# A change to a kernel

A Trainium2 kernel in raw Bass. Each change is traced through the code before it is run; then its result is given, and at the end why.

## The inputs

From the reference program:

~~~python
kernel_name = 'mk_adaln_d1_jaxref_r8_a32c88'
~~~

The reference program's inputs, by name, type and shape:

~~~text
L0_attn_hidden_states: float32 [4, 512, 512]
L0_attn_Wq: float32 [4096, 512]
L0_attn_Wkr: float32 [512, 512]
L0_attn_Wdk: float32 [512, 512]
L0_attn_Wupk: float32 [512, 512]
L0_attn_Wupv: float32 [1024, 512]
L0_attn_Wo: float32 [512, 4096]
L0_ffn_router_weight: float32 [64, 512]
L0_ffn_router_bias: float32 [64]
L0_ffn_expert_bias: float32 [64, 512]
L0_c: float32 [4, 512]
L0_wmod: float32 [512, 3072]
~~~

## The kernel

This version passes the check below. Parts that the changes do not touch are left out, as marked.

~~~python
from contextlib import ExitStack
import numpy as np
import concourse.bass as bass
from concourse import mybir
F32 = mybir.dt.float32
F32R = mybir.dt.float32r
ALU = mybir.AluOpType
ACT = mybir.ActivationFunctionType
P = 128
BATCH, SEQ, HID = 4, 512, 512
HEADS, KV, HD = 32, 8, 128
GROUP = HEADS // KV
LOW = 64
ROPE_HALF = 32
EXPERTS = 64
CH = HID // P
QT = SEQ // P
TILES = BATCH * QT
UNITS = KV * BATCH
ALL = UNITS * GROUP
# ... lines 21 to 25 left out
KVC = NOPE + HD
CAUSAL = P * QT * (QT + 1) // 2
# ... lines 28 to 35 left out
FIRST_PARTS = [2 if c == "wk" else 1 for c in FIRST_CHUNKS]
FIRST = len(FIRST_CHUNKS)
SUB = 32
SUBS = P // SUB
BY_PE = ALL - 1
PAIRS = (ALL - 2) // 2
UPPER, LOWER = (2, 3), (0, 1)
TILE_ORDER = UPPER + LOWER
# ... lines 44 to 48 left out
KEY_OFFSET = {0: 0, 1: 512, 3: 896, 2: 1024}
T_PARTS = [("s3", [0]), ("s2", [1, 3]), ("pv", [2])]
# ... lines 51 to 64 left out
def passes(a, b):
    return [(a[0], b[1]), (a[1], b[0]), (a[0], b[0])]
# ... lines 67 to 72 left out
def chunk_landed(g, i):
    parts = [2 if c == "wk" else 1 for c in CHUNKS]
    per = sum(parts[j] for j in range(i % 2, len(CHUNKS), 2))
    first = sum(FIRST_PARTS[j] for j in range(i % 2, FIRST, 2))
    local = sum(parts[j] for j in range(i % 2, i + 1, 2))
    return g * (16 * per) + 16 * (first + local)
def first_landed(i):
    return 16 * sum(FIRST_PARTS[j] for j in range(i % 2, i + 1, 2))
def part_range(n):
    keys = T_PARTS[n][1]
    return KEY_OFFSET[keys[0]], sum((QT - kb) * P for kb in keys)
# ... lines 84 to 93 left out
def build(nc, A, out):
    ctx = ExitStack()
    with ctx:
# ... lines 97 to 129 left out
        for ws, n, size in ((PT_end, "PT_end", CAUSAL), (OT_end, "OT_end", SEQ), (OT_late, "OT_late", SEQ)):
            for p in ("hi", "lo"):
                ws.append(under_w.take(f"{n}_{p}", [P, size], F32R))
# ... lines 133 to 139 left out
        PT = [PT_hi, whole.take("PT_lo", [P, 2 * CAUSAL], F32R)]
        blocks_at = whole.at
        blocks = whole.take("blocks", [P, CAUSAL])
        blocks_v = blocks[:].rearrange("p (j s a) -> p s j a", j=SUBS, a=SUB)
# ... lines 144 to 183 left out
        for i, (lo_at, hi_at) in enumerate(((after2.at, after2.at + 4 * HID), (fourth[1], fourth[2]))):
# ... lines 185 to 191 left out
        for tiles in (gate1, shift2, scale2):
# ... lines 193 to 206 left out
        wup_hi = [r.take(f"wup_hi{i}", [P, CH, 2 * KVC], F32R)
                  for i, r in enumerate((early, Region(hi_start + SHARED * hT_bytes)))]
# ... lines 209 to 219 left out
        c_silu = under_blocks.take("c_silu", [P, CH, SUB])
# ... lines 221 to 235 left out
        wmod = [Region(at + 2 * hT_bytes).take(f"wmod{j}", [P, CH, HID]) for j, at in enumerate((hi_start, lo_start))]
# ... lines 237 to 240 left out
        bank = {n: ctx.enter_context(nc.psum_tensor(f"bank_{n}", [P, 512], F32))
# ... lines 242 to 249 left out
        v_raw = kv_raw[:].rearrange("p (i k a) -> p k i a", i=SUBS, a=SUB)
        v_parts = [w[:].rearrange("p k (i a) -> p k i a", a=SUB) for w in v]
        blocks_d = [nc.dram_tensor(f"blocks{i}", [P, CAUSAL], F32).ap() for i in range(2)]
        mod_d = nc.dram_tensor("mod_scratch", [6, BATCH, HID], F32).ap()
# ... lines 254 to 271 left out
        def heads_out(t):
            return [w[:] for w in (OT_late if moved(t) else OT_end)]
        def place_of(t):
            return slice(t % 2 * CAUSAL, (t % 2 + 1) * CAUSAL)
        def parts_of(t):
            return [w[:, place_of(t)] for w in PT] if t < ALL - 2 else [w[:] for w in (PT_late if moved(t) else PT_end)]
        def raw_of(t):
            if t == 2 * PAIRS - 2:
                return PT_first_raw[:]
            return PT_raw[:, place_of(t)] if t < ALL - 2 else PT_late_raw[:]
        def pair_done(p, tiles):
            return 2 * p + (1 if (tiles == UPPER) == (p < PAIRS - 1) else 2)
        LAST_PARTS = [(ALL - 1, LOWER), (ALL - 1, UPPER), (ALL - 2, LOWER), (ALL - 2, UPPER)]
        def head_done(t, tiles):
            return 2 * PAIRS + LAST_PARTS.index((t, tiles)) + 1
        def OT_of(p, tiles):
            return OT_upper if (p, tiles) in ((PAIRS - 2, LOWER), (PAIRS - 1, UPPER)) else OT
        def pair_bank(p, tiles):
            return bank[{(0, LOWER): "o0", (PAIRS - 1, UPPER): "s1"}.get((p, tiles), "pv")]
        def last_bank(t, tiles):
            return bank["s2" if moved(t) else "s3" if tiles == LOWER else "s1"]
        def last_queries(ap, t, tiles):
            if moved(t):
                return ap.rearrange("p (i q a) -> p i q a", i=SUBS, a=SUB)[:, :, tiles[0]:tiles[-1] + 1]
            return ap[:, tiles[0] * P:(tiles[-1] + 1) * P]
        def last_in_order(ap, t, tiles):
            if moved(t):
                return ap.rearrange("p (q i a) -> p i q a", i=SUBS, a=SUB)[:, :, tiles[0]:tiles[-1] + 1]
            return ap[:, tiles[0] * P:(tiles[-1] + 1) * P]
        def pair_queries(ap):
            return ap.rearrange("p (i q a) -> p i q a", q=2, a=SUB)
        def pair_in_order(ap):
            return ap.rearrange("p (q i a) -> p i q a", q=2, a=SUB)
# ... lines 305 to 310 left out
        def moved(t):
            return t < BY_PE
# ... lines 313 to 351 left out
        dve_tp, pool_t = sem("dve_tp"), sem("pool_t")
        dve_t = sem("dve_t")
        pe_s, pe_qp, pe_pv, pe_upper = sem("pe_s"), sem("pe_qp"), sem("pe_pv"), sem("pe_upper")
        act_t, act_exp, act_norm, act_q, act_o = (sem("act_t"), sem("act_exp"), sem("act_norm"), sem("act_q"),
                                                  sem("act_o"))
        dve_s, dve_low, dve_ri, dve_r, dve_o = (sem("dve_s"), sem("dve_low"), sem("dve_ri"), sem("dve_r"),
                                                sem("dve_o"))
        pool_a, pool_q = sem("pool_a"), sem("pool_q")
        pe_t, act_e, dve_e = sem("pe_t"), sem("act_e"), sem("dve_e")
# ... lines 361 to 376 left out
        def reader(name):
# ... lines 378 to 383 left out
            return pe_pv, lambda u: GROUP * u + int(name[2]) // 2 * 2 + 3
# ... lines 385 to 403 left out
        def tensor_program(pe):
            def modulation(j):
# ... lines 406 to 408 left out
                for c in range(CH):
                    if j == 0:
                        pe.wait_ge(d_wmod0[c], 16)
                    for k in range(CH):
                        mm = pe.matmul(bank[f"o{j}"][k * SUB:(k + 1) * SUB, 0:P], c_silu[:, c, :],
                                       wmod[j][:, c, k * P:(k + 1) * P], start=(c == 0), stop=(c == CH - 1))
                mm.then_inc(pe_mod, 1)
            def late_modulation(j):
                pe.wait_ge(d_wmod[j], 16 * CH)
                for c in range(CH):
                    for k in range(CH):
                        mm = pe.matmul(bank["s1"][k * SUB:k * SUB + BATCH, 0:P], c_keep[:, c, :],
                                       wmod_late[:, c, k * P:(k + 1) * P], start=(c == 0), stop=(c == CH - 1))
                mm.then_inc(pe_mod, 1)
            def transpose_modulation():
                pe.wait_ge(dve_mod, MOD_DONE[1])
                pe.wait_ge(d_ident, 16)
                for j in range(2):
                    mm = pe.transpose(bank["pv"][:, j * P:(j + 1) * P], modrow[:, j, :], ident[:])
                mm.then_inc(pe_modT, 1)
            def transpose_h(n):
# ... lines 430 to 440 left out
                for j in range(QT):
                    mm = pe.transpose(h_bank(n)[:, j * P:(j + 1) * P], y[:, QT * b + j, c * P:(c + 1) * P], ident[:])
                mm.then_inc(pe_xt, 1)
            def combine(i):
# ... lines 445 to 450 left out
                for m in range(CH):
                    if i == 0:
                        pe.wait_ge(split_lo, m + 2)
                    for k, (down, up) in enumerate(passes(wdk, (wup_hi[n % 2], wup_lo[n % 2]))):
                        mm = pe.matmul(ps[:, 0:2 * KVC], down[:, m, c * P:(c + 1) * P], up[:, m, :],
                                       start=(m == 0 and k == 0), stop=(m == CH - 1 and k == 2))
                mm.then_inc(pe_comb, 1)
# ... lines 458 to 466 left out
            def q_proj(t):
# ... lines 468 to 477 left out
                for c in range(CH):
                    for n, (w, x) in enumerate(passes(wq, hT)):
                        mm = pe.matmul(q_bank(t)[:], w[:, h, c, :], x[:, b * CH + c, :],
                                       start=(c == 0 and n == 0), stop=(c == CH - 1 and n == 2))
                mm.then_inc(pe_qp, 1)
            def k_proj(u):
                if u > 1:
                    pe.wait_ge(dve_s, score_read(GROUP * (u - 1) + 2, 2))
                if u == 1:
                    pe.wait_ge(act_comb, COMBINED - 1)
                if u == SHARED - 1:
                    pe.wait_ge(pool_h, SHARED * CH)
                if u == AGAIN:
                    pe.wait_ge(pool_h, BATCH * CH)
                wait_weights(u, "wk")
                b = place(u)[1]
                for c in range(CH):
                    for n, (w, x) in enumerate(passes(wk, hT)):
                        mm = pe.matmul(k_bank(u)[:], w[:, c, :], x[:, b * CH + c, :],
                                       start=(c == 0 and n == 0), stop=(c == CH - 1 and n == 2))
                mm.then_inc(pe_k, 1)
            def v_proj(u):
                if u == 1:
                    pe.wait_ge(act_comb, COMBINED)
                else:
                    pe.wait_ge(dve_kr, u + 1)
                if u > 1:
                    pe.wait_ge(dve_s, score_read(GROUP * u, 2))
                wait_weights(u, "wv")
                b = place(u)[1]
                for c in range(CH):
                    for n, (w, x) in enumerate(passes(wv, hT)):
                        mm = pe.matmul(v_bank(u)[:], w[:, c, :], x[:, b * CH + c, :],
                                       start=(c == 0 and n == 0), stop=(c == CH - 1 and n == 2))
                mm.then_inc(pe_v, 1)
            def scores(t, tiles, before=None, now=None):
                if tiles[0] == tile_order(t)[0]:
                    pe.wait_ge(pool_q, t + 1)
                    if t % GROUP == 0:
                        pe.wait_ge(pool_k, t // GROUP + 1)
                    if t > 0:
                        pe.wait_ge(dve_s, score_read(t - 1, 0))
                    if t > 5:
                        pe.wait_ge(dve_r, min(t + 2, ALL))
                u, h = t // GROUP, t % GROUP
                for qt in tiles:
                    if qt == 2 and h == 3 and 0 < u < LAST_UNIT:
                        pe.wait_ge(dve_kr, u + 2)
                    if qt == 2 and h == 1 and u > 1:
                        pe.wait_ge(dve_vt, u + 1)
                    if before is not None and logits_bank(t - 2) == f"s{qt}":
                        tile_waits((bias, before - 2), last=EARLY_TILES - 1)
                    if qt == 1 and t - 2 in MOD_STEPS:
                        pe.wait_ge(dve_mod, MOD_READ[MOD_STEPS[t - 2]])
                    if qt == 1 and before is not None:
                        tile_waits((h2T_copy, before - 1), last=EARLY_TILES - 1)
                    if qt == 1 and now is not None:
                        tile_waits((wT_copy, now - 4), last=EARLY_TILES - 1)
                    q_hi, q_lo = (q[:, qt * P:(qt + 1) * P] for q in qT[t % 2])
                    keys = (qt + 1) * P
                    if qt == 0:
                        pe.matmul(both_bank, q_hi, kT_both[:, :, 0:keys], start=True, stop=False)
                        mm = pe.matmul(score_bank[qt], q_lo, kT[0][:, 0:keys], start=False, stop=True)
                    else:
                        for n, (q, k) in enumerate(passes((q_hi, q_lo), kT)):
                            mm = pe.matmul(score_bank[qt], q, k[:, 0:keys], start=(n == 0), stop=(n == 2))
                    mm.then_inc(pe_s, 1)
            def transpose_part(t, n):
                name, keys = T_PARTS[n]
                start = KEY_OFFSET[keys[0]]
                if n == 0:
                    pe.wait_ge(act_norm, 2 * t + 1)
                if name == "pv":
                    pe.wait_ge(dve_o, pair_done(PAIRS - 1, LOWER))
                for kb in keys:
                    for qt in reversed(range(kb, QT)):
                        if n == 0 and qt == 1:
                            pe.wait_ge(act_norm, 2 * t + 2)
                        o = KEY_OFFSET[kb] - start + (qt - kb) * P
                        mm = pe.transpose(bank[name][:, o:o + P], row(t, qt)[:, kb * P:(kb + 1) * P], ident[:])
                mm.then_inc(pe_t, 1)
            def low_parts(t):
                return 2 * t if t < 2 * PAIRS - 1 else 2 * (t - 1)
# ... lines 561 to 586 stand in the diff
                ps = p_part[:].rearrange("p (i k) -> p i k", i=2 * SUBS)
                for kb in range(tiles[-1] + 1):
                    first = max(kb, tiles[0])
                    at = KEY_OFFSET[kb] // SUBS + (first - kb) * SUB
                    size = (tiles[-1] + 1 - first) * SUB
                    mm = pe.matmul(to[:, :, (first - tiles[0]) * SUB:], v_part[:, kb, :], ps[:, :, at:at + size],
                                   start=(start and kb == 0), stop=(stop and kb == tiles[-1]))
                return mm
            def values_last_pair():
                p = PAIRS - 1
                pe.wait_ge(act_t, 2 * (2 * PAIRS))
                pe.wait_ge(dve_o, pair_done(p, LOWER) - 1)
                pair_products(p, LOWER, 1, True, False)
                pair_products(p, LOWER, 2, False, False)
                pe.wait_ge(dve_s, score_read(ALL - 1, 0))
                pair_products(p, UPPER, 1, True, False)
                pair_products(p, UPPER, 2, False, False)
                pe.wait_ge(dve_t, 4)
                pe.wait_ge(pool_t, low_parts(2 * p))
                for tiles in (LOWER, UPPER):
                    pair_products(p, tiles, 0, False, True).then_inc(pe_pv, 1)
            def out_pair(p, tiles, some=None):
                u = 2 * p // GROUP
                heads = [2 * p % GROUP, 2 * p % GROUP + 1]
                pe.wait_ge(dve_o, pair_done(p, tiles))
                for h in heads:
                    wait_weights(u, f"wo{h}")
                if p == 0:
                    if 2 in (some or tiles):
                        pe.wait_ge(act_h, BATCH * CH)
                    if 3 in (some or tiles):
                        pe.wait_ge(dve_r, 7)
                    elif tiles == LOWER:
                        pe.wait_ge(dve_vt, 2)
                for j in some or tiles:
                    if heads[0] == 0 and 0 < u < LAST_UNIT:
                        pe.wait_ge(dve_y, added(u - 1, j))
                    for h in heads:
                        o_at = (2 * (j - tiles[0]) + h % 2) * P
                        for n, (o, w) in enumerate(passes(OT_of(p, tiles), wo)):
                            mm = pe.matmul(bank[f"o{j}"][:], o[:, o_at:o_at + P], w[:, h, :],
                                           start=(u < LAST_UNIT and h == 0 and n == 0),
                                           stop=(u < LAST_UNIT - 1 and h == GROUP - 1 and n == 2))
                    if heads[1] == GROUP - 1:
# ... lines 631 to 659 stand in the diff
                wait_weights(LAST_UNIT, f"wo{h}")
                for n, (o, w) in enumerate(passes(heads_out(t), wo)):
                    mm = pe.matmul(bank[f"o{j}"][:], o[:, j * P:(j + 1) * P], w[:, h, :],
                                   start=False, stop=(t == ALL - 2 and n == 2))
                if t == ALL - 2:
                    mm.then_inc(pe_op, 1)
            def ffn_transpose(i, ps):
                if 0 <= i < TILES:
                    pe.wait_ge(normed, i + 1)
                    for c in range(CH):
                        mm = pe.transpose(bank[ps][:, c * P:(c + 1) * P], normal_of(i)[:, c * P:(c + 1) * P], ident[:])
                    mm.then_inc(transposed, 1)
            def ffn_logits(i, ps):
                if 0 <= i < TILES:
                    pe.wait_ge(h2T_copy, i + 1)
                    pe.wait_ge(d_router, 32)
                    for c in range(CH):
                        mm = pe.matmul(bank[ps][:, 0:EXPERTS], h2T(i)[:, c * P:(c + 1) * P], router[:, c, :],
                                       start=(c == 0), stop=(c == CH - 1))
                    mm.then_inc(logits_done, 1)
            def ffn_weights_T(i, ps):
                if 0 <= i < TILES:
                    pe.wait_ge(w_lo, i + 1)
                    pe.transpose(bank[ps][:, 0:P], weight[i % W_RING][:].bitcast(F32), ident[:]).then_inc(wT, 1)
            def ffn_rows(i, ps):
                pe.wait_ge(h2T_copy, i + 1)
                pe.wait_ge(diagonals, 1)
                pe.wait_ge(dve_y, added(LAST_UNIT, i - EARLY_TILES))
                for c in range(CH):
                    at = slice(c * P, (c + 1) * P)
                    pe.matmul(bank[ps][:, at], h2T(i)[:, at], diagonal[:, c, :], start=(c == 0), stop=False)
            def ffn_mix(i, ps):
                if 0 <= i < TILES:
                    pe.wait_ge(wT_copy, i + 1)
                    if i % QT == 0:
                        pe.wait_ge(e_lo, i // QT + 1)
                    hi, lo = experts[i // QT % 2]
                    pe.matmul(bank[ps][:], weightT[i % W_RING][:], lo[:], start=(i < EARLY_TILES), stop=False)
                    pe.matmul(bank[ps][:], weightT[i % W_RING][:], hi[:], start=False, stop=True).then_inc(mix_done, 1)
            def tile_waits(*pairs, last=TILES - 1):
                for s, i in pairs:
                    if i >= 0:
                        pe.wait_ge(s, min(i, last) + 1)
            def step(t):
                u, h, n, before = t // GROUP, t % GROUP, ffn_tile(t), ffn_tile(t - 1)
                scores(t + 1, tile_order(t + 1), before, n)
                if h % 2 == 1 and t > 1:
                    values_pair(t // 2 - 1, LOWER)
                if 2 < t < ALL - 3:
                    q_proj(t + 3)
                if h == 1 and 0 < u < LAST_UNIT:
                    k_proj(u + 1)
                if h == 3 and 0 < u < LAST_UNIT:
                    v_proj(u + 1)
                if h % 2 == 1 and t > 1:
                    out_pair(t // 2 - 1, UPPER)
                if t in MOD_STEPS:
                    pe.wait_ge(dve_s, score_read(t + 1, 0))
                    late_modulation(MOD_STEPS[t])
                if n is not None:
                    pe.wait_ge(dve_s, score_read(t + 1, 0))
                    ffn_mix(early(n - 4), "s1")
                    ffn_logits(early(n - 2), logits_bank(t))
                if h % 2 == 0 and t > 2:
                    out_pair(t // 2 - 2, LOWER)
                if n is not None:
                    tile_waits((mixed, n - 4), last=EARLY_TILES - 1)
                    ffn_transpose(early(n - 1), "s1")
                if h % 2 == 0 and t > 0:
                    if t < ALL - 2:
                        values_pair(t // 2 - 1, UPPER)
                    else:
                        values_last_pair()
                if before is not None:
                    pe.wait_ge(dve_s, score_read(t + 1, 0))
                    ffn_weights_T(early(before - 3), "s1")
            combine(0)
            combine(1)
            combine(2)
            modulation(0)
            combine(3)
            modulation(1)
            transpose_h(0)
            transpose_h(1)
            transpose_modulation()
            combine(4)
            combine(5)
            transpose_h(2)
            combine(6)
            transpose_h(3)
            combine(7)
            combine(8)
            transpose_h(4)
            transpose_h(5)
            combine(9)
            pe.wait_ge(pool_h, CH)
            k_proj(0)
            transpose_h(6)
            pe.wait_ge(pool_h, CH)
            pe.wait_ge(dve_pro, MODT)
            q_proj(0)
            transpose_h(7)
            combine(10)
            q_proj(1)
            combine(11)
            pe.wait_ge(act_comb, SOON)
            pe.wait_ge(dve_h, 2 * CH)
            scores(0, QUERY_ORDER)
            q_proj(2)
            combine(12)
            scores(1, QUERY_ORDER)
            combine(13)
            q_proj(3)
            combine(14)
            pe.wait_ge(pool_h, CH)
            v_proj(0)
            scores(2, QUERY_ORDER)
            transpose_h(8)
            combine(15)
            transpose_h(9)
            transpose_h(10)
            pe.wait_ge(pool_h, 2 * CH)
            q_proj(4)
            transpose_h(11)
            transpose_h(12)
            pe.wait_ge(pool_h, 2 * CH)
            k_proj(1)
            transpose_h(13)
            scores(3, QUERY_ORDER)
# ... lines 789 to 796 stand in the diff
            out_pair(0, UPPER, [2])
            scores(5, tile_order(5))
            out_pair(0, UPPER, [3])
            q_proj(7)
            out_pair(0, LOWER)
            values_pair(1, UPPER)
            for t in range(5, BY_PE):
                step(t)
            for n in range(len(T_PARTS)):
                transpose_part(BY_PE, n)
            out_pair(PAIRS - 1, LOWER)
            values_last(ALL - 1, LOWER)
            values_last(ALL - 1, UPPER)
            values_last(ALL - 2, LOWER)
            for t in (ALL - 1, ALL - 2):
                for j in LOWER:
                    out_last(t, j)
            values_last(ALL - 2, UPPER)
            a, b, c, d = range(EARLY_TILES, TILES)
            out_pair(PAIRS - 1, UPPER, [2])
            ffn_transpose(a, "pv")
            out_last(ALL - 1, 2)
            out_last(ALL - 2, 2)
            ffn_logits(a, "s1")
            out_pair(PAIRS - 1, UPPER, [3])
            ffn_transpose(b, "s3")
            out_last(ALL - 1, 3)
            out_last(ALL - 2, 3)
            ffn_logits(b, "s2")
            ffn_transpose(c, "pv")
            tile_waits((bias, a))
            ffn_weights_T(a, "s1")
            ffn_rows(a, "o0")
            ffn_mix(a, "o0")
            ffn_logits(c, "s3")
            tile_waits((bias, b))
            ffn_transpose(d, "s2")
            ffn_rows(b, "o1")
            ffn_weights_T(b, "pv")
            ffn_logits(d, "s1")
            ffn_mix(b, "o1")
            ffn_rows(c, "o2")
            tile_waits((bias, c))
            ffn_weights_T(c, "s3")
            ffn_mix(c, "o2")
            ffn_rows(d, "o3")
            tile_waits((bias, d))
            ffn_weights_T(d, "s1")
            ffn_mix(d, "o3")
        def scalar_program(act):
            def split_down():
                for m in range(CH):
                    act.wait_ge(d_wdk[m], 16)
                    act.activation(wdk[0][:, m, :], wdk_in[:, m, :], ACT.Copy).then_inc(split_w, 1)
            def split_up(n):
                act.wait_ge(d_wup[n % 2], 16 * (n // 2 + 1))
                if n > 1:
                    act.wait_ge(pe_comb, CH * (n - 1))
                act.activation(wup_hi[n % 2][:], wup_in[n % 2][:], ACT.Copy).then_inc(split_w, 1)
            def combine(i):
                act.wait_ge(pe_comb, i + 1)
                if i >= 4:
                    act.wait_ge(d_wc[i % 4], 16 * (i // 4))
                act.activation(wc_out[i % 4][:], bank[COMBINE_BANKS[i]][:, 0:2 * KVC], ACT.Copy).then_inc(act_comb, 1)
            def normalise_x(b):
                act.wait_ge(pool_ln, 4 * (b + 1))
                for j in range(QT):
                    i = QT * b + j
                    m = act.activation(y[:, i, :], y[:, i, :], ACT.Identity, bias=shift_x[:, i:i + 1], scale=rstd[:, i:i + 1])
                m.then_inc(act_xn, 1)
            def split_h(n):
                act.wait_ge(dve_h, n + 1)
                if n == 2 * CH:
                    act.wait_ge(pe_mod, 2)
                act.activation(hT[0][:, n, :], h_raw[:, n, :], ACT.Copy).then_inc(act_h, 1)
            def modulate_and_split_h(n):
                b, c = n // CH, n % CH
                act.wait_ge(pe_xt, n + 1)
                act.wait_ge(dve_pro, MODT)
                scale, bias = modT[:, 1, c, b:b + 1], modT[:, 0, c, b:b + 1]
# ... lines 877 to 882 left out
            def split_chunk(g, i):
# ... lines 884 to 886 left out
                if name[:2] == "wo":
                    if g > 0:
                        act.wait_ge(pe_pv, reader(name)[1](SHARED * g - 1))
# ... lines 890 to 905 left out
            def v_split_hi(u):
                act.wait_ge(d_vr[u % 2], 16 * SUBS * (u // 2 + 1))
                if u > 0:
                    act.wait_ge(pe_pv, GROUP * u)
# ... lines 910 to 922 left out
            def split_part_hi(n):
                at, size = part_range(n)
                act.wait_ge(pe_t, n + 1)
                act.activation(PT_end[0][:, at:at + size], bank[T_PARTS[n][0]][:, 0:size], ACT.Copy).then_inc(act_e, 1)
            def split_moved_hi(t):
                act.wait_ge(d_tr[t % 2], 16 * SUBS * (t // 2 + 1))
                if 1 < t < ALL - 2:
                    act.wait_ge(pe_pv, t // 2 * 2)
                for half in range(2):
                    at = slice(half * CAUSAL // 2, (half + 1) * CAUSAL // 2)
                    act.activation(parts_of(t)[0][:, at], raw_of(t)[:, at], ACT.Copy).then_inc(act_t, 1)
            def pair_split_hi(p, tiles):
                act.wait_ge(pe_pv, pair_done(p, tiles))
                if tiles == LOWER and p < PAIRS - 2:
# ... lines 937 to 940 left out
                act.activation(pair_in_order(OT_of(p, tiles)[0][:]), pair_queries(pair_bank(p, tiles)[:]),
                               ACT.Copy).then_inc(act_o, 1)
            def last_split_hi(t, tiles):
                act.wait_ge(pe_pv, head_done(t, tiles))
                act.activation(last_in_order(heads_out(t)[0], t, tiles), last_queries(last_bank(t, tiles)[:], t, tiles),
                               ACT.Copy).then_inc(act_o, 1)
            def ffn_normal(i):
                if 0 <= i < TILES:
                    s = small[i % F_RING]
                    act.wait_ge(offset, i + 1)
                    if i >= EARLY_TILES:
                        act.wait_ge(shifted, EARLY_TILES)
                        act.wait_ge(pool_t, 2 * (2 * PAIRS - 2))
# ... lines 954 to 995 left out
            def step(t):
                u, h, n, before = t // GROUP, t % GROUP, ffn_tile(t), ffn_tile(t - 1)
                if h % 2 == 1 and t > 3:
                    pair_split_hi(t // 2 - 1, UPPER)
# ... lines 1000 to 1018 left out
                if t == ALL - 3:
                    pair_split_hi(PAIRS - 2, LOWER)
# ... lines 1021 to 1116 left out
            pair_split_hi(0, UPPER)
# ... lines 1118 to 1123 left out
            pair_split_hi(PAIRS - 1, LOWER)
            pair_split_hi(PAIRS - 1, UPPER)
            for n in range(len(T_PARTS)):
# ... lines 1127 to 1147 left out
        def vector_program(dve):
# ... lines 1149 to 1175 left out
            def transpose_modulation():
                dve.wait_ge(pe_modT, 1)
                dve.tensor_copy(modT[:].rearrange("p j c b -> p (j c) b"),
                                bank["pv"][:, 0:2 * P].rearrange("p (a b) -> p a b", b=SUB)[:, :, 0:BATCH]).then_inc(dve_pro, 1)
# ... lines 1180 to 1222 left out
            def transpose_values(u):
                dve.wait_ge(pe_v, u + 1)
                dve.wait_ge(pool_k, u + 1)
                dve.transpose(kv_raw[:].rearrange("p (j k a) -> p k j a", j=SUBS, a=SUB),
                              v_bank(u)[:].rearrange("p (k j b) -> p k j b", j=SUBS, b=SUB)).then_inc(dve_vt, 1)
# ... lines 1228 to 1250 left out
            def split_part_lo(n):
                at, size = part_range(n)
                dve.wait_ge(act_e, n + 1)
                dve.tensor_tensor(PT_end[1][:, at:at + size], bank[T_PARTS[n][0]][:, 0:size],
                                  PT_end[0][:, at:at + size].bitcast(F32), ALU.subtract).then_inc(dve_e, 1)
            def transpose_blocks(t, tiles=QUERY_ORDER):
# ... lines 1257 to 1259 left out
                for qt in tiles:
                    if qt == 1:
                        dve.wait_ge(act_norm, 2 * t + 2)
                    keys = row(t, qt).rearrange("p (k j b) -> p k j b", j=SUBS, b=SUB)
                    whole_keys = min(qt + 1, 3)
                    ins = dve.transpose(blocks_v[:, qt:qt + 3 * whole_keys - 2:3], keys[:, 0:whole_keys])
                    if qt == 3:
                        dve.transpose(blocks_v[:, KEY_OFFSET[3] // P], keys[:, 3])
                if tiles[-1] == QUERY_ORDER[-1]:
                    ins.then_inc(dve_tp, 1)
            def split_moved_lo(t, halves=(0, 1)):
                for half in halves:
                    at = slice(half * CAUSAL // 2, (half + 1) * CAUSAL // 2)
                    dve.wait_ge(act_t, 2 * t + half + 1)
                    hi, lo = parts_of(t)
                    dve.tensor_tensor(lo[:, at], raw_of(t)[:, at], hi[:, at].bitcast(F32), ALU.subtract).then_inc(dve_t, 1)
            def pair_split_lo(p, tiles):
                dve.wait_ge(act_o, pair_done(p, tiles))
                hi, lo = OT_of(p, tiles)
                dve.tensor_tensor(pair_in_order(lo[:]), pair_queries(pair_bank(p, tiles)[:]), pair_in_order(hi[:].bitcast(F32)),
                                  ALU.subtract).then_inc(dve_o, 1)
            def last_split_lo(t, tiles):
                hi, lo = heads_out(t)
                dve.wait_ge(act_o, head_done(t, tiles))
                dve.tensor_tensor(last_in_order(lo, t, tiles), last_queries(last_bank(t, tiles)[:], t, tiles),
                                  last_in_order(hi.bitcast(F32), t, tiles), ALU.subtract).then_inc(dve_o, 1)
# ... lines 1286 to 1388 left out
            def step(t):
                u, h, n, before = t // GROUP, t % GROUP, ffn_tile(t), ffn_tile(t - 1)
                if h % 2 == 1 and t > 3:
                    pair_split_lo(t // 2 - 1, UPPER)
# ... lines 1393 to 1401 left out
                if h == 2 and 0 < u < LAST_UNIT:
                    add_out(u - 1, UPPER)
# ... lines 1404 to 1411 left out
                if t == ALL - 3:
                    pair_split_lo(PAIRS - 2, LOWER)
# ... lines 1414 to 1428 left out
                elif moved(t + 1):
# ... lines 1430 to 1501 left out
            pair_split_lo(0, UPPER)
# ... lines 1503 to 1505 left out
            pair_split_lo(PAIRS - 1, LOWER)
            pair_split_lo(PAIRS - 1, UPPER)
            for n in range(len(T_PARTS)):
# ... lines 1509 to 1511 left out
            last_split_lo(ALL - 1, UPPER)
# ... lines 1513 to 1529 left out
            last_split_lo(ALL - 2, UPPER)
# ... lines 1531 to 1545 left out
        def pool_program(pool):
# ... lines 1547 to 1571 left out
            def split_moved_lo(t, halves=(0, 1)):
                for half in halves:
                    at = slice(half * CAUSAL // 2, (half + 1) * CAUSAL // 2)
                    pool.wait_ge(act_t, 2 * t + half + 1)
                    hi, lo = parts_of(t)
                    pool.tensor_tensor(lo[:, at], raw_of(t)[:, at], hi[:, at].bitcast(F32),
                                       ALU.subtract).then_inc(pool_t, 1)
# ... lines 1579 to 1729 left out
        def sync_program(sp):
# ... lines 1731 to 1738 left out
            def store_row(row, tile):
                for c in range(CH):
                    sp.dma_start(mod_d[row][:, c * P:(c + 1) * P], tile[c * SUB:c * SUB + BATCH, :]).then_inc(d_mod, 16)
# ... lines 1742 to 1762 left out
            def load_piece(g, name, slot):
                to = stage[slot]
                if name.startswith("wo"):
                    src = A["wo"][bass.ts(g * GROUP + int(name[2]), P), :]
                    sp.dma_start(to[:], src).then_inc(d_w[slot], 16)
                elif name.startswith("wq"):
                    src = A["wq"][bass.ts(g * GROUP + int(name[2]), P), :]
                    sp.dma_start(to[:], src).then_inc(d_w[slot], 16)
                elif name == "wv":
                    src = wc_rows[bass.ts(g, P), :].rearrange("p (c k) -> p c k", c=CH)[:, :, NOPE:KVC]
                    sp.dma_start(to[:].rearrange("p (c k) -> p c k", c=CH), src).then_inc(d_w[slot], 16)
                else:
                    cols = to[:].rearrange("p (a k) -> p a k", k=2 * ROPE_HALF)
# ... lines 1776 to 1778 left out
                    for_c = to[:].rearrange("p (c a k) -> p c a k", c=CH, a=2)[:, :, :, ROPE_HALF:2 * ROPE_HALF]
# ... lines 1780 to 1794 left out
            def store_split(g, i):
                name = CHUNKS[i]
                sp.wait_ge(pool_w, chunk_event(g, i) + 1 if g >= 0 else FIRST)
                for part, w in enumerate(chunk_target(name)):
                    sp.dma_start(split_d[name][g if i < 4 else g + 1, part], w.bitcast(F32)).then_inc(d_ws[name], 16)
            def load_split(name, u):
# ... lines 1801 to 1803 left out
                for part, w in enumerate(chunk_target(name)):
                    sp.dma_start(w.bitcast(F32), split_d[name][place(u)[0], part]).then_inc(d_wl[name], 16)
            def store_blocks(t):
                sp.wait_ge(dve_tp, t + 1)
                if t >= 2:
                    sp.wait_ge(d_tr[t % 2], 16 * SUBS * (t // 2))
                sp.dma_start(blocks_d[t % 2], blocks[:]).then_inc(d_tw[t % 2], 16)
            def store_values(u):
                sp.wait_ge(dve_vt, u + 1)
                if u >= 2:
                    sp.wait_ge(d_vr[u % 2], 16 * SUBS * (u // 2))
                sp.dma_start(vblocks_d[u % 2], kv_raw[:]).then_inc(d_vw[u % 2], 16)
            def load_values(u):
                sp.wait_ge(d_vw[u % 2], 16 * (u // 2 + 1))
                rows = vblocks_d[u % 2].rearrange("(i b) (j x) -> j b i x", b=SUB, j=SUBS)
                for j in range(SUBS):
                    to = kv_raw[j * SUB:(j + 1) * SUB, :].rearrange("p (i x) -> p i x", i=SUBS)
                    sp.dma_start(to, rows[j]).then_inc(d_vr[u % 2], 16)
            def load_transposed(t):
# ... lines 1823 to 1825 left out
                elif t == 2 * PAIRS - 2:
                    sp.wait_ge(shifted, EARLY_TILES)
                elif t > 1:
                    sp.wait_ge(pe_pv, t // 2 * 2)
                rows = blocks_d[t % 2].rearrange("(i b) (j x) -> j b i x", b=SUB, j=SUBS)
                for j in range(SUBS):
                    to = raw_of(t)[j * SUB:(j + 1) * SUB, :].rearrange("p (i x) -> p i x", i=SUBS)
                    sp.dma_start(to, rows[j]).then_inc(d_tr[t % 2], 16)
            def load_row(b, n):
# ... lines 1835 to 1838 left out
                to, row = ((gate1, GATE1_ROW), (shift2, GATED_SHIFT_ROW), (scale2, GATED_SCALE_ROW))[n]
                sp.dma_start(to[b][:], mod_d[row, b:b + 1, :].broadcast_to([P, HID])).then_inc(d_rows[b], 16)
# ... lines 1841 to 1861 left out
            def load_column(n):
                if n < 2 * BATCH:
                    kind, b = divmod(n, BATCH)
                    src, to = mod_d[(SHIFT2_ROW, SCALE2_ROW)[kind], b, :], modT_rows[:, kind, b]
                else:
                    src, to = mod_d[GATE2_ROW, BATCH - 1, :], gate_columns[:]
                sp.dma_start(to, src.rearrange("(c p) -> p c", p=P), allow_slow_non_contiguous=True).then_inc(d_modT, 16)
# ... lines 1869 to 1925 left out
            for t in range(1, ALL):
                if t % 2 == 1 and moved(t) and t > 1:
# ... lines 1928 to 1949 left out
                if moved(t + 1):
# ... lines 1951 to 1983 left out
            for m, s in enumerate(d_out):
# ... lines 1985 to 2032 left out
~~~

## The check

Each version is built for the chip and then run in the instruction-level simulator with its race detector on. The run must end, and the outputs must be finite and agree with the reference within bounds. A version can fail by a data race, a semaphore race, a deadlock, NaN or inf, wrong values, a read of memory that it has not written, or a refusal by the build. The simulator fills memory that was never written with NaN and refuses most reads of bytes that still belong to an earlier tile. The race detector takes semaphore waits and drains, with what follows from them, as order. Queue order serves between TensorE's matmuls and transposes, except in the row-tile case below; on another engine it does not order a compute instruction's write after an earlier compute instruction's read, whatever the distance. It also counts as data races, when nothing orders them, two engines on one PSUM bank and 32-partition quadrant, reads included; two matmuls from different row tiles of one tiling mode into one bank and quadrant; and two Pool instructions in which different Q7 cores both read or both write the same 16 partitions, the cores being counted from each operand's start partition. A wait on an engine's compute instruction covers its earlier compute instructions. Most reads of SBUF or PSUM bytes last written under another tensor's name are refused, padding included.

## Change 1, to the kernel above

~~~diff
--- before.py
+++ after.py
@@ -561,26 +561,20 @@
             def values_pair(p, tiles):
                 t = 2 * p
                 if p == 0:
-                    pe.wait_ge(dve_t, 2)
                     pe.wait_ge(dve_r, 5)
-                pe.wait_ge(pool_t, low_parts(t + 1))
+                pe.wait_ge(act_t, 2 * (t + 2))
                 if t % GROUP == 0:
                     pe.wait_ge(dve_v, t // GROUP + 1)
                 if pair_done(p, tiles) > 2:
                     pe.wait_ge(dve_o, pair_done(p, tiles) - 1)
                 elif tiles == LOWER:
                     pe.wait_ge(dve_kr, 2)
-                to = pair_bank(p, tiles)[:].rearrange("p (i k) -> p i k", i=2 * SUBS)
-                last_key = tiles[-1]
-                for kb in range(last_key + 1):
-                    first = max(kb, tiles[0])
-                    at = KEY_OFFSET[kb] // SUBS + (first - kb) * SUB
-                    size = (last_key + 1 - first) * SUB
-                    for n, (a, w) in enumerate(passes(v, PT)):
-                        ps = w[:].rearrange("p (i k) -> p i k", i=2 * SUBS)[:, :, at:at + size]
-                        mm = pe.matmul(to[:, :, (first - tiles[0]) * SUB:], a[:, kb, :], ps,
-                                       start=(kb == 0 and n == 0), stop=(kb == last_key and n == 2))
-                mm.then_inc(pe_pv, 1)
+                pair_products(p, tiles, 1, True, False)
+                pair_products(p, tiles, 2, False, False)
+                if p == 0:
+                    pe.wait_ge(dve_t, 2)
+                pe.wait_ge(pool_t, low_parts(t + 1))
+                pair_products(p, tiles, 0, False, True).then_inc(pe_pv, 1)
             def pair_products(p, tiles, n, start, stop):
                 v_part, p_part = passes(v, PT)[n]
                 to = pair_bank(p, tiles)[:].rearrange("p (i k) -> p i k", i=2 * SUBS)
@@ -631,29 +625,37 @@
                         mm.then_inc(pe_op, 1)
                     elif j == UPPER[-1]:
                         mm.then_inc(pe_upper, 1)
+            def last_products(t, tiles, n, start, stop):
+                v_part, p_part = passes(v, parts_of(t))[n]
+                last_key = tiles[-1]
+                for kb in range(last_key + 1):
+                    first = max(kb, tiles[0])
+                    if moved(t):
+                        to = last_bank(t, tiles)[:].rearrange("p (i k) -> p i k", i=SUBS)[:, :, first * SUB:
+                                                                                   (last_key + 1) * SUB]
+                        at = KEY_OFFSET[kb] // SUBS + (first - kb) * SUB
+                        ps = p_part[:].rearrange("p (i k) -> p i k", i=SUBS)[:, :, at:at + (last_key + 1 - first) * SUB]
+                    else:
+                        at = KEY_OFFSET[kb] + (first - kb) * P
+                        to = last_bank(t, tiles)[:, first * P:(last_key + 1) * P]
+                        ps = p_part[:, at:at + (last_key + 1 - first) * P]
+                    mm = pe.matmul(to, v_part[:, kb, :], ps, start=(start and kb == 0), stop=(stop and kb == last_key))
+                return mm
             def values_last(t, tiles):
+                if moved(t):
+                    pe.wait_ge(act_t, 2 * (t + 1))
+                else:
+                    pe.wait_ge(act_e, len(T_PARTS))
+                    if tiles == UPPER:
+                        pe.wait_ge(dve_o, pair_done(PAIRS - 1, UPPER))
+                last_products(t, tiles, 1, True, False)
+                last_products(t, tiles, 2, False, False)
                 if moved(t):
                     pe.wait_ge(pool_t, low_parts(t) - 1)
                     pe.wait_ge(dve_t, 5)
                 else:
                     pe.wait_ge(dve_e, len(T_PARTS))
-                    if tiles == UPPER:
-                        pe.wait_ge(dve_o, pair_done(PAIRS - 1, UPPER))
-                last_key = tiles[-1]
-                for kb in range(last_key + 1):
-                    first = max(kb, tiles[0])
-                    for n, (a, w) in enumerate(passes(v, parts_of(t))):
-                        if moved(t):
-                            to = last_bank(t, tiles)[:].rearrange("p (i k) -> p i k", i=SUBS)[:, :, first * SUB:
-                                                                                       (last_key + 1) * SUB]
-                            at = KEY_OFFSET[kb] // SUBS + (first - kb) * SUB
-                            ps = w[:].rearrange("p (i k) -> p i k", i=SUBS)[:, :, at:at + (last_key + 1 - first) * SUB]
-                        else:
-                            at = KEY_OFFSET[kb] + (first - kb) * P
-                            to = last_bank(t, tiles)[:, first * P:(last_key + 1) * P]
-                            ps = w[:, at:at + (last_key + 1 - first) * P]
-                        mm = pe.matmul(to, a[:, kb, :], ps, start=(kb == 0 and n == 0), stop=(kb == last_key and n == 2))
-                mm.then_inc(pe_pv, 1)
+                last_products(t, tiles, 0, False, True).then_inc(pe_pv, 1)
             def out_last(t, j):
                 h = t % GROUP
                 pe.wait_ge(dve_o, head_done(t, LOWER if j in LOWER else UPPER))
@@ -789,8 +791,8 @@
             transpose_h(14)
             v_proj(1)
             q_proj(5)
+            values_pair(0, UPPER)
             transpose_h(15)
-            values_pair(0, UPPER)
             scores(4, tile_order(4))
             values_pair(0, LOWER)
             q_proj(6)
~~~

### Trace

1. The diff, hunk by hunk.
- `values_pair`: waits `act_t` before the first products. It issues products 1 and 2, then waits `dve_t` (p = 0) and `pool_t`, then issues product 0. Banks pv, o0 and s1; tensors `PT` and `v`.
- New `last_products`: one product of `passes(v, parts_of(t))` per call, into `last_bank`.
- `values_last`: products 1 and 2 now follow `act_t` or `act_e`. Product 0 follows `pool_t`/`dve_t` or `dve_e`. Banks s3, s1 and s2.
- Prologue: `values_pair(0, UPPER)` moves ahead of `transpose_h(15)`.

2. Constants. ALL = 8*4*4 = 128, PAIRS = 63, BY_PE = 127, so `moved(126)` is true and `moved(127)` is false. `passes(a, b)` gives n=0 (hi, lo), n=1 (lo, hi), n=2 (hi, hi). Only n=0 reads the low part of the probabilities. Products 1 and 2 read the high part, which ScalarE writes. The split by semaphore has the right operands.

3. Is the `act_t` target right? `split_moved_hi(t)` increments twice per tile, and `split_moved_lo` waits `2 * t + half + 1`. For p=0 the wait is 2*(0+2) = 4, both halves of tiles 0 and 1. For p=30, t=60, it is 124, tiles 0 to 61. For p=61, t=122, it is 248, tiles 0 to 123. `values_last(126)` waits 254, tiles 0 to 126. The targets match the halves read.

4. Does the accumulation survive the reordering? Product 1 has start only at kb=0. For UPPER, first = 2 and `to[:, :, 0:]` is the full bank. For LOWER, first = 0, again the full bank. Later kb values touch a suffix of each 64-column block and add. Product 0 has start False and stop at the last key. The Trainium skill's PSUM page says a start matmul clears the written bits of the whole bank and later ones add where the bit is set. Every column is therefore set once and then summed. In `last_products` for tile 127, LOWER: kb=0 covers columns 0:256 and kb=1 covers 128:256. UPPER covers 256:512 at kb=0, 1 and 2, then 384:512 at kb=3. The sums are the same, in another order.

5. Are the pair banks free when products 1 and 2 begin? For pairs past the first, `pe.wait_ge(dve_o, pair_done(p, tiles) - 1)` still comes before any product. It covers the previous VectorE split of the bank. `v` is still guarded by `dve_v` at t % 4 == 0. For p=0 UPPER (bank pv) the remaining guards are `dve_r` 5 and `act_t` 4. The earlier users of pv stand in lines left out. No printed line shows a conflict.

6. Can the moved `values_pair(0, UPPER)` wait for something that needs `transpose_h(15)`? It needs `dve_r` 5, `act_t` 4, `dve_v` 1, `dve_t` 2 and `pool_t` 2. ScalarE's `modulate_and_split_h(n)` waits `pe_xt` n+1, and its place relative to `split_moved_hi(1)` is left out. This stays open, and no weight rests on it.

7. Now the last tiles. Before, every product of tile 127 followed `pe.wait_ge(dve_e, len(T_PARTS))`. That wait protected the low half of `PT_end`. Did it also protect a bank? `last_bank(127, LOWER)`: not moved and LOWER, so s3. `T_PARTS[0]` is `("s3", [0])`, so `transpose_part(127, 0)` writes the four key-0 transposes into s3, columns 0:512.

8. Readers of s3 after the transposes:
- ScalarE `split_part_hi(0)` copies `bank["s3"][:, 0:512]` and increments `act_e`.
- VectorE `split_part_lo(0)` waits `act_e` 1, subtracts from the same `bank["s3"][:, 0:512]`, and increments `dve_e` to 1.
The VectorE read ends only with `dve_e` 1. It cannot start before `act_e` 1.

9. What holds the new first write? In `values_last(127, LOWER)`, `moved(t)` is false, so it waits `act_e` 3. tiles is LOWER, so the `dve_o` wait is skipped. Then `last_products(127, LOWER, 1, True, False)` writes s3 columns 0:256 with start=True. The `dve_e` wait comes only after products 1 and 2.

10. Does another wait order VectorE's `split_part_lo(0)` before that write?
- `act_e` 3: `split_part_hi(n)` waits only `pe_t` n+1, so ScalarE can reach 3 with no VectorE part split finished.
- `transpose_part(127, 2)` on pv waits `dve_o` for `pair_done(62, LOWER)`: (False) == (False) is true, so 2*62+1 = 125.
- `out_pair(62, LOWER)` waits the same 125.
- VectorE's tail is `pair_split_lo(62, LOWER)`, `pair_split_lo(62, UPPER)`, then the loop over parts. `dve_o` 125 is the first of these, ahead of `split_part_lo(0)`.
- `wait_weights(..., "wo")` concerns weight chunks; its body is left out, and by its printed role it does not name the part splits.
Nothing printed reaches `dve_e` 1.

11. The overlap in detail: TensorE overwrites s3 columns 0:256 on all 128 partitions while VectorE may be reading columns 0:512 on those partitions. That is a write after a read with no wait between two engines on the same bytes. The Trainium skill's PSUM page adds that a TensorE write and a VectorE read in one bank and quadrant at once is a `PSUM_COLLISION`. The first finding is an unordered pair in bank s3.

12. The other last writes. `values_last(127, UPPER)` goes to s1, where `pair_products(62, UPPER)` was, and waits `dve_o` 126 before its products: closed. It also follows the `dve_e` 3 wait of the LOWER call. `values_last(126, LOWER)` and UPPER use s2, which held `T_PARTS[1]`. By then `dve_e` 3 has been met in queue order on TensorE, so VectorE's s2 read is closed. For UPPER after LOWER in s2, the start matmul clears bits over the bank, but LOWER's sum is complete and its data stays. The columns are disjoint, as before.

13. Weighing. The arithmetic, targets and pair banks hold. The prologue move is open on unseen lines, with a possible hang if ScalarE treats chunk 15 early. The printed lines show a definite missing order on s3: the removed `dve_e` guard also released the bank, and `act_e` covers only one of its two readers. The forecast is a data race between TensorE's product 1 of tile 127 LOWER and VectorE's `split_part_lo(0)`.

Verdict before the run: it fails with a data race (chance of passing: 6 in 100).

### Result

The version failed with a data race.

~~~text
PsumBankConflict: PSUM bank conflict (core 0): PE WRITE(bank_s3) and the earlier DVE READ(bank_s3) both use PSUM bank 0, partitions 0-31, and nothing orders them: the earlier instruction is DVE instruction #3443 and engine PE is only synchronized with DVE instructions through #3441.
Prior Instruction I-20618 : DVE TensorTensor wait:S[act_e]>=1 out=[dt.float32r@PT_end_lo_69_set:[[1280, 128], [1, 512]]] in=[dt.float32@bank_s3_set:[[512, 128], [1, 512]], dt.float32@PT_end_hi_68_set:[[1280, 128], [1, 512]]] op=AluOpType.subtract  update:S[dve_e]++1
Current Instruction I-15246 :  PE Matmult wait:S[act_e]>=3 out=[dt.float32@bank_s3_set:[[512, 128], [1, 256]]] in=[dt.float32r@PT_end_hi_68_set:[[1280, 128], [1, 256]], dt.float32r@v_lo_90_set:[[512, 128], [1, 128]]] start_tensor_calc=True stop_tensor_calc=False tile_size=(128, 128) tile_position=(0, 0) 
~~~

## Trying a fix

Steps 9 to 11 found this: the message's PE write to `bank_s3` behind `act_e` 3 is product 1 of tile 127 LOWER, and DVE #3443 is `split_part_lo(0)`. PE knows DVE only through #3441. The repair must supply `dve_e` 1 before that product; step 12 clears the other last writes.

~~~diff
--- before.py
+++ after.py
@@ -647,4 +647,5 @@
                 else:
                     pe.wait_ge(act_e, len(T_PARTS))
+                    pe.wait_ge(dve_e, 1)
                     if tiles == UPPER:
                         pe.wait_ge(dve_o, pair_done(PAIRS - 1, UPPER))
~~~

`dve_e` 1 comes from VectorE's only read of s3 after the transposes, so the first product of tile 127 starts after it. That split needs only `act_e` 1 and earlier VectorE work, so no cycle appears. The wait for 3 still guards the low parts. The run had already passed the prologue move. The remaining risk is a later fault around s2, or one in tile 126's early products, which the printed waits seem to cover. Chance of passing: 90 in 100.

The patched version passed the check.

The run confirms that `dve_e` 1 removes the race and, on this check, that no later fault follows; the patched version was not run on a chip. The patch cures the fault and keeps the early products. On the UPPER call the added wait is already met, since `dve_e` 3 stands before it. The forecast's "only read of s3 after the transposes" is false: `last_split_lo(ALL - 1, LOWER)` reads s3 too, after tile 127's products.

## Why change 1 failed

The deciding rule is that every read of a PSUM bank and quadrant must be ordered, by waits or drains and what follows from them, before TensorE overwrites it; the message reports that this order is missing for VectorE's read. The kernel before the change waited `dve_e` 3 ahead of all products of tile 127. That guarded the low half of `PT_end` and also released s3.

A chip could be harmed too, depending on timing. The matmul can overwrite values still to be subtracted, and the Trainium skill's PSUM page says a simultaneous TensorE write and VectorE read in one bank and quadrant raises `PSUM_COLLISION` and mostly gives the reader wrong data.

The trace in hindsight. The forecast was right, and by the real cause; steps 8 to 10 decided it. Recounted, these hold: 124, 248 and 254 for `act_t`, 125 for `dve_o`, s3 columns 0:512 read and 0:256 written. One detail of step 1 is false: it lists s1 among the banks of `values_pair`. The printed calls of `values_pair` stop at pair 61 and use only pv and o0; s1 belongs to pair 62 UPPER, which `values_last_pair` issues. The verdict does not rest on it. Step 5 is also wrong to place all the earlier users of bank pv in left-out lines: the printed `transpose_modulation` of TensorE writes it and that of VectorE reads it. TensorE waits `dve_pro` for `MODT` ahead of `q_proj(0)`, well before the moved call, but the value of `MODT` is left out.

Step 10 leaned on the left-out body of `wait_weights`; the message confirms that nothing there orders the pair. Steps 5 and 6 left open the earlier users of bank pv and ScalarE's order around chunk 15. The patched version keeps the early `values_pair(0, UPPER)`, so the check finds neither a conflict nor a hang there. It also keeps the early products of the pairs and of tiles 126 and 127.

To carry over. When a matmul's wait is relaxed from the low-part semaphore to the high-part one because its operand needs only the high part, list every engine that still reads the PSUM bank it starts to overwrite. The dropped wait may have been the bank's only release.
